# A change to a kernel

A Trainium2 kernel in raw Bass. Each change is traced through the code before it is run; then its result is given, and at the end why.

## The inputs

From the reference program:

~~~python
kernel_name = 'mk_conv_attn_hybrid_d2_conv_nhwc256_r2_672dbb'
~~~

The reference program's inputs, by name, type and shape:

~~~text
x: float32 [4, 32, 32, 128]
L0_conv_v_w: float32 [128, 256]
L0_conv_v_b: float32 [256]
L0_conv_qd_w: float32 [128, 144]
L0_conv_qd_b: float32 [144]
L0_conv_qs_w: float32 [128, 72]
L0_conv_qw_w: float32 [128, 72]
L0_conv_qw_b: float32 [72]
L0_conv_out_w: float32 [256, 128]
L0_conv_out_b: float32 [128]
L0_conv_prior: float32 [1, 1, 1, 1, 9, 2]
L0_conv_dscale: float32 [1, 1, 1, 8, 1, 1]
L1_attn_W_x: float32 [256, 128]
L1_attn_b_x: float32 [256]
L1_attn_W_slice: float32 [32, 32]
L1_attn_b_slice: float32 [32]
L1_attn_W_temp: float32 [1, 32]
L1_attn_b_temp: float32 [1]
L1_attn_W_out: float32 [128, 256]
L1_attn_b_out: float32 [128]
L1_ffn_Wr: float32 [128, 8]
L1_ffn_br: float32 [8]
L1_ffn_ln_g: float32 [8, 128]
L1_ffn_ln_b: float32 [8, 128]
L1_ffn_W1: float32 [8, 128, 512]
L1_ffn_b1: float32 [8, 512]
L1_ffn_W2: float32 [8, 512, 128]
L1_ffn_b2: float32 [8, 128]
~~~

## The kernel

This version passes the check below. Parts that the changes do not touch are left out, as marked.

~~~python
from contextlib import ExitStack
from collections import namedtuple
import concourse.bass as bass
from concourse import mybir
F32 = mybir.dt.float32
I32 = mybir.dt.int32
U32 = mybir.dt.uint32
ALU = mybir.AluOpType
ACT = mybir.ActivationFunctionType
AX = mybir.AxisListType.X
P = 128
B, HH, WW, C = 4, 32, 32, 128
N = HH * WW
NT = N // P
TILES = B * NT
G, GC, K = 8, 32, 9
NI, NU, NV = 2, 2, 3
NA = NU * NV
AK = NA * K
HALF_ROWS = 64
GRID = 32
NJ = 2
SETS = 86
SET_TILES = NI * NA
CHUNK_SETS = (18, 18, 18, 16, 16)
CHUNK = max(CHUNK_SETS)
CHUNK_FIRST = (0, 18, 36, 54, 70)
PARTS = 2
PAIRS = ((5, 4), (5, 4), (5, 4), (4, 4), (4, 4))
DEPTH = 4
AM = SETS // NJ * NV
KINDS = 2 + NU
IMAGES_GROUPS = B * G
COLS = 4 * G * K
QN = SET_TILES * G * K
COLUMN_STEPS = NT + (SET_TILES - NT) // 2
TURN_STEPS = G // 2
MAX_SCALE = 6.0
GN_GROUP = 4
HG, S, DH = 4, 32, 32
LOG_NEG_LOG_EPS = 2.625792
EPS = 1e-5
E, HID = 8, 512
HJ = HID // P
EJ = E * HJ
TOP = 2
ROWS = TOP * NT + E - 1
TURNS = (ROWS + 3) // 4
CHUNKS = (0, 8, 16, ROWS)
RING = 4
TAIL_RING = RING + 8
GROUP_SLOTS = PARTS * len(CHUNK_SETS)
SLOTS = G * GROUP_SLOTS
LAST = IMAGES_GROUPS * GROUP_SLOTS
ALL_CHUNKS = LAST // PARTS
PREP_SLOTS = 22
COLUMN_SLOTS = tuple(range(11, 11 + COLUMN_STEPS))
COLUMN, TURN, SCALE = 4, 30, 40
TURN_PREP = tuple((29 + h, TURN + h) for h in range(TURN_STEPS))
PE_PREP = ((0, 0), (4, 2), (6, 3)) + tuple((COLUMN_SLOTS[c], COLUMN + c) for c in range(COLUMN_STEPS)) + TURN_PREP
ACT_PREP = (((0, 0), (6, 3)) + tuple((COLUMN_SLOTS[c], COLUMN + c) for c in range(1, NT))
            + ((21, SCALE), (25, 27)) + TURN_PREP)
DVE_PREP = (((1, 1), (4, 2), (7, 3), (8, 20), (9, 15))
            + tuple((COLUMN_SLOTS[c], COLUMN + c) for c in range(COLUMN_STEPS))
            + ((22, SCALE), (23, 21), (24, 22), (25, 16), (26, 19), (27, 23)))
SP_PREP = ((21, 11), (33, 12))
TURN_SLOT = 8
PE_STEPS = {7: ("turn_tn",), 8: ("xpT0",), 9: ("xpT1",), 10: ("temps",), 11: ("xp0",), 13: ("xp1",),
# ... lines 69 to 71 left out
ACT_STEPS = {4: ("std",), 7: ("tnT",), 8: ("xpT0",), 9: ("xpT1",), 16: ("logits0",), 17: ("logits1",),
             18: ("logits2", "exp0"), 19: ("logits3",), 20: ("exp1",), 21: ("e0",), 22: ("e1",), 24: ("M",),
             27: ("std1",), 31: ("std2", "xt"), 34: ("exp",), 38: ("gateT",)}
DVE_STEPS = {3: ("stats",), 5: ("normalise",), 7: ("bout",), 10: ("temps",), 11: ("recip0",), 12: ("xp0",),
# ... lines 76 to 79 left out
WEIGHT_SLOT = 38
SORT_SLOT, SORT_SLOTS = 38, 12
ROW_SLOT = 50
TURN_ROWS_SLOTS = (54, 54, 55, 55, 56, 56)
TILE_SLOTS = tuple(range(57, 81))
PICK_SLOT, PICK_SLOTS = 82, 12
ADD_SLOT, ADD_SLOTS = 94, 5
LAST_SLOT = ADD_SLOT + ADD_SLOTS
assert len(TILE_SLOTS) == ROWS + 1 and len(TURN_ROWS_SLOTS) == TURNS
EVENTS = """
constants_made small_constants conv_weights_loaded weights_loaded x_first_loaded x_rest_loaded
conv_consts weights_turned ffn_turned turned_copied ln_cols_copied setup_done own_wait
x_transposed x_copied out_bias_added gn_chain channel_stats group_mean spread group_var group_std normalised
differenced columns_summed columns_biased values_copied sigmoid_done position_chain edges_taken edge_chain
weights_ready
rows_turned rows_copied values_stored rows_stored
rows_even rows_odd values_even values_odd
x_away x_within x_ready y_away y_within y_ready a_summed a_taken out_summed out_copied
projected conv_added
ln_chain ln_stats ln_std ln_recip tile_normalised tn_turned tnT_copied xpT_summed xpT_copied
temps_summed scale_chain rtemp_ready xp_summed xp_copied bout_added logits_summed logits_biased logits_done
max_chain max_done exp_done norm_chain scale_done e_turned e_copied slice_sums bdE_done M_summed M_copied
attn_out attn_added en_chain en_stats1 en_std1 en_stats2 en_std2 en_ready
xn_ready xt_turned xt_copied router_summed router_chain exp_ready gate_chain gate_done gate_turned
gateT_copied b2_summed b2_added
sort_consts rows_zeroed own_chain ranks_summed rank_chain slots_ready tiles_ready columns_ready rows_sorted
tiles_loaded_0 tiles_loaded_1 tiles_loaded_2 tiles_turned tiles_scaled
ring_0 ring_1 ring_2 ring_3 ring_4 ring_5 ring_6 ring_7 ring_8 ring_9 ring_10 ring_11
hidden_summed hidden_ready expert_summed expert_copied expert_stored rows_picked rows_added image_stored
"""
def prep_steps(table, slot):
    return [(b, step) for b in range(1, B) for when, step in table if PREP_SLOTS * (b - 1) + when == slot]
def turn_of(slot):
    return [q for q in range(TURNS) if TURN_ROWS_SLOTS[q] == slot]
def tile_of(slot):
    return [i for i in range(ROWS + 1) if TILE_SLOTS[i] == slot]
def works(b, slot):
    return [(image, at) for image, at in ((b - 2, slot + SLOTS), (b - 1, slot)) if image >= 0]
def last_of(table, slot):
    return [step for when, step in table if when < slot][-1:]
def share_of(slot, first, slots, count):
    at = slot - first
    return range(count * at // slots, count * (at + 1) // slots) if 0 <= at < slots else range(0)
def conv_attn_moe(nc, t_in, out):
    x_d = t_in["x"].rearrange("b h w c -> (b h w) c").rearrange("(b t p) c -> b p t c", t=NT, p=P)
    out_d = out.rearrange("b h w c -> (b h w) c").rearrange("(b t p) c -> b p t c", t=NT, p=P)
    with ExitStack() as ctx:
        def sb(name, shape, dt=F32):
            return ctx.enter_context(nc.sbuf_tensor(name, shape, dt))
        def sem(name):
            return ctx.enter_context(nc.semaphore(name))
# ... lines 131 to 133 left out
        rows_dram = nc.dram_tensor("set_rows", [B, P, G * KINDS * SETS], F32, kind="Internal").ap()
        sorted_dram = nc.dram_tensor("sorted_rows", [ROWS * P, C], F32, kind="Internal").ap()
        expert_dram = nc.dram_tensor("expert_rows", [ROWS * P, C], F32, kind="Internal").ap()
        values_dram = nc.dram_tensor("group_values", [B, G, N, GC], F32, kind="Internal").ap()
# ... lines 138 to 176 left out
        count = sb("count", [P, GRID])
        zeros = sb("zeros", [P, P])
        ones = sb("ones", [P, P])
        earlier = sb("earlier", [P, P])
# ... lines 181 to 187 left out
        asb = sb("asb", [P, GRID, NI, AM])
        osp = sb("osp", [P, 2, NI, NU, NJ * AM])
        REGION = 11776
        region = sb("region", [P, REGION])
        at = [0]
        def part(n):
            at[0] += n
            assert at[0] <= REGION, at[0]
            return region[:, at[0] - n:at[0]]
# ... lines 197 to 220 left out
        grid_i = early[:, 4 * G * K + 2 * pos_n:4 * G * K + 2 * pos_n + GRID].bitcast(I32)
# ... lines 222 to 281 left out
        g_w = sb("g_w", [P, TOP, NT])
        rl = sb("rl", [P, NT, E])
        top_v = sb("top_v", [P, NT, 8])
        top_i = sb("top_i", [P, NT, 8], U32)
        top_f = sb("top_f", [P, NT, 2])
        g_d = sb("g_d", [P, NT])
        g_e = sb("g_e", [P, NT])
        g_den = sb("g_den", [P, NT])
        ps = ctx.enter_context(nc.psum_tensor("ps", [P, 8, 512], F32))
        PRODUCT_BANK = (4, 0, 2, 4, 0, 2, 4, 0, 2, 0)
        POSITIONS_MADE, EARLY_CLEAR, TURN_CLEAR, EDGE_CLEAR, ALL_MADE = 9, 10, 13, 14, 22
        def pcol(bank, t):
            return ps[:, bank + t // 4, (t % 4) * P:(t % 4 + 1) * P]
        def two(bank):
            return ps[:, bank:bank + 2, :].rearrange("p a n -> p (a n)")
        def image(b):
            return x_tok[:, b * NT:(b + 1) * NT, :]
        def bank_of(b, use):
            return 6 if b < B - 1 else (6, 4, 2, 0)[use % 4]
        def hidden_bank(b, i):
            return 6 if b < B - 1 else i % 4
        def expert_bank(b, i):
            return 7 if b < B - 1 else 4 + i % 2
        def ring_of(b, i):
            size = RING if b < B - 1 else TAIL_RING
            r = i % size
            woven = (B - 1) * len(range(r, ROWS, RING)) if r < RING else 0
            return r, (b * len(range(r, ROWS, RING)) if b < B - 1 else woven) + i // size + 1
        def ring_part(r, w):
            return ring[:, r, w, :] if r < RING else tail_ring[:, r - RING, w, :]
# ... lines 312 to 314 left out
        def prep_bank(b, c):
            return 6 if b else 6 - 2 * (c % 2)
        def turn_bank(b, h):
            return 6 if b else 6 - 2 * h
        def project_bank(ig):
            return 6 if ig < IMAGES_GROUPS - 1 else 4
        def rows_of(ig):
            return rowstage[:, ig, :, :] if ig < 2 else rw[:, ig % 2, :, :]
        def wait_rows(eng, ig):
            if ig < 2:
                eng.wait_ge(s.rows_copied, 1)
            else:
                eng.wait_ge(rows_loaded[ig % 2], 16 * (ig // 2))
        def chunk_of(ch):
            cc = ch % len(CHUNK_SETS)
            return ch // len(CHUNK_SETS), CHUNK_FIRST[cc], CHUNK_SETS[cc]
        def first_column(n):
            at = n % GROUP_SLOTS
            return NV * sum(sum(PAIRS, ())[:at]), NV * PAIRS[at // PARTS][at % PARTS]
        def own_wait(eng):
            eng.sem_inc(s.own_wait, 1)
        block = ctx.enter_context(nc.Block())
        loads = {"conv": 0, "rest": 0}
        @block.sync
        def _(sp):
            def load(dst, src, which="rest"):
                loads[which] += 1
                sp.dma_start(dst, src).then_inc(s.weights_loaded if which == "rest" else s.conv_weights_loaded, 16)
            def bc(ap, n, rows=P):
                return ap.rearrange("(o n) -> o n", o=1).broadcast_to([rows, n])
            def load_conv_weights():
                nk = G * K
# ... lines 347 to 385 left out
            def store_values(b):
                sp.wait_ge(s.columns_biased, COLUMN_STEPS * b + 1)
                sp.wait_ge(s.values_copied, (NT - 1) * (b + 1))
                for g in range(G):
                    sp.dma_start(values_dram[b][g].rearrange("(t p) c -> p t c", p=P),
                                 v_sb[:, :, g * GC:(g + 1) * GC]).then_inc(s.values_stored, 16)
            def store_rows(b):
                sp.wait_ge(s.rows_copied, TURN_STEPS * (b + 1))
                sp.dma_start(rows_dram[b], rowstage.rearrange("p g r n -> p (g r n)")).then_inc(s.rows_stored, 16)
            def load_rows_of(ig):
                b, g = ig // G, ig % G
                if ig == 2 or g == 0:
                    sp.wait_ge(s.rows_stored, 16 * (b + 1))
                if ig >= 4:
                    sp.wait_ge(s.x_away, len(CHUNK_SETS) * (ig - 1))
                    sp.wait_ge(s.y_ready, NU * len(CHUNK_SETS) * (ig - 1))
                sp.dma_start(rw[:, ig % 2, :, :].rearrange("p r n -> p (r n)"),
                             rows_dram[b][:, g * KINDS * SETS:(g + 1) * KINDS * SETS])\
                  .then_inc(rows_loaded[ig % 2], 16)
            def load_values(ig):
                b, g = ig // G, ig % G
                if g == 0:
                    sp.wait_ge(s.values_stored, 16 * G * (b + 1))
                if ig >= 2:
                    sp.wait_ge(s.out_summed, ig - 1)
                for j in range(4):
                    sp.dma_start(vd[j * GRID:(j + 1) * GRID, ig % 2, :, :].rearrange("p x c -> p (x c)"),
                                 values_dram[b][g].rearrange("(y x) c -> y (x c)", x=GRID))\
                      .then_inc(values_loaded[ig % 2], 16)
            def store_image(b):
                sp.wait_ge(s.rows_added, TOP * NT * (b + 1))
                sp.dma_start(out_d[b], image(b)).then_inc(s.image_stored, 16)
            def load_weights(b, i):
# ... lines 419 to 425 left out
                if r == RING:
                    sp.wait_ge(s.out_summed, IMAGES_GROUPS)
                e = sp.value_load(owner_no[0:1, i:i + 1], min_val=0, max_val=E - 1)
                sp.dma_start(ring_part(r, 0), t_in["L1_ffn_W1"][bass.ds(e, 1), :, :].rearrange("e d h -> d (e h)"))\
# ... lines 430 to 433 left out
            def load_rows(b):
                sp.wait_ge(s.rows_sorted, 16 * TOP * NT * (b + 1))
                for q in range(3):
                    sp.dma_start(rows_in[:, CHUNKS[q]:CHUNKS[q + 1], :],
                                 sorted_dram.rearrange("(i p) c -> p i c", p=P)[:, CHUNKS[q]:CHUNKS[q + 1], :])\
                      .then_inc(tiles_loaded[q], 16)
            def store_rows_out(b, q):
                sp.wait_ge(s.expert_copied, ROWS * b + CHUNKS[q + 1])
                if b:
                    sp.wait_ge(s.rows_picked, 16 * TOP * NT * b)
                sp.dma_start(expert_dram.rearrange("(i p) c -> p i c", p=P)[:, CHUNKS[q]:CHUNKS[q + 1], :],
                             rows_out[:, CHUNKS[q]:CHUNKS[q + 1], :]).then_inc(s.expert_stored, 16)
# ... lines 446 to 460 left out
            def side(b, slot):
                if b == 0:
                    for image_no, step in prep_steps(SP_PREP, slot):
                        if step == 11:
                            store_values(image_no)
                        else:
                            store_rows(image_no)
                for b_, at in works(b, slot):
                    work(b_, at)
# ... lines 470 to 489 left out
        def _(pl):
# ... lines 491 to 495 left out
            def block_diagonal(m, size, done):
                v = m[:, :].rearrange("p (a c) -> p a c", c=size)
                pl.affine_select(out=v, in_=v, compare_op=ALU.is_ge, fill=0.0, base=0,
                                 pattern=[[-size, P // size], [0, size]], channel_multiplier=1)\
                  .then_inc(s.constants_made, 1)
                pl.wait_ge(s.constants_made, done + 1)
                pl.affine_select(out=v, in_=v, compare_op=ALU.is_ge, fill=0.0, base=size - 1,
                                 pattern=[[size, P // size], [0, size]], channel_multiplier=-1)\
                  .then_inc(s.constants_made, 1)
# ... lines 505 to 509 left out
            pl.iota(row_i[:, :], pattern=[[0, 2]], base=0, channel_multiplier=1).then_inc(s.constants_made, 1)
            pl.iota(grid_i, pattern=[[1, GRID]], base=0, channel_multiplier=0).then_inc(s.constants_made, 1)
            pl.memset(vbias[:, :], 0.0).then_inc(s.constants_made, 1)
            pl.memset(turn_flat.rearrange("p (m n) -> p m n", n=HALF_ROWS)[:, :, AK:HALF_ROWS], 0.0)\
# ... lines 514 to 536 left out
            def sort_rows(b, m):
                c, t = m // NT, m % NT
                if m == 0:
                    pl.wait_ge(s.slots_ready, b + 1)
                    pl.wait_ge(s.xn_ready, b + 1)
                    pl.wait_ge(s.rows_zeroed, 16)
                    for q in range(3):
                        if b:
                            pl.wait_ge(tiles_loaded[q], 16 * b)
                pl.indirect_dma_start(sorted_dram,
                                      bass.IndirectOffsetOnAxis(ap=row_no[:, m:m + 1], axis=0),
                                      xn_tok[:, t, :], None).then_inc(s.rows_sorted, 16)
            def pick_rows(b, m):
                if m == 0:
                    pl.wait_ge(s.expert_stored, 16 * 3 * (b + 1))
                    if b:
                        pl.wait_ge(s.rows_added, TOP * NT * b)
                pl.indirect_dma_start(picked[:, m, :], None, expert_dram,
                                      bass.IndirectOffsetOnAxis(ap=row_no[:, m:m + 1], axis=0))\
                  .then_inc(s.rows_picked, 16)
            def side(b, slot):
                for b_, at in works(b, slot):
                    for m in share_of(at, SORT_SLOT, SORT_SLOTS, TOP * NT):
                        sort_rows(b_, m)
                    for m in share_of(at, PICK_SLOT, PICK_SLOTS, TOP * NT):
                        pick_rows(b_, m)
            def y_distances(ch):
                ig, first, sets = chunk_of(ch)
                if first == 0:
                    wait_rows(pl, ig)
                if ch >= DEPTH:
                    pl.wait_ge(s.a_summed, PARTS * (ch - DEPTH + 1))
                pl.tensor_tensor(ysb[:, ch % DEPTH, 0:sets, NU - 1, :],
                                 rows_of(ig)[:, 1, first:first + sets].rearrange("p (s o) -> p s o", o=1)
                                 .broadcast_to([P, sets, GRID]),
                                 count[:, :].rearrange("p (o q) -> p o q", o=1).broadcast_to([P, sets, GRID]),
                                 ALU.subtract).then_inc(s.y_away, 1)
            def weigh(ch):
                ig, first, sets = chunk_of(ch)
                pl.wait_ge(s.y_within, ch + 1)
                for u in range(NU):
                    pl.tensor_tensor(ysb[:, ch % DEPTH, 0:sets, u, :], ysb[:, ch % DEPTH, 0:sets, NU - 1, :],
                                     rows_of(ig)[:, 2 + u, first:first + sets].rearrange("p (s o) -> p s o", o=1)
                                     .broadcast_to([P, sets, GRID]), ALU.mult).then_inc(s.y_ready, 1)
            pl.wait_ge(s.small_constants, 2)
            y_distances(0)
# ... lines 583 to 597 left out
        def _(pe):
# ... lines 599 to 652 left out
            def query(bank, t):
                first = 256 * (t // NV) + t % NV
                return pe.matmul(ps[0:SETS, bank, 0:COLS],
                                 xwide[:, first:first + NV * SETS].rearrange("p (s r) -> p s r", r=NV)[:, :, 0],
                                 wq[:, :], start=True, stop=True)
            def turn_weights():
                pe.wait_ge(s.weights_loaded, 16 * loads["rest"])
                pe.wait_ge(s.group_std, 2)
                for h in range(2):
                    pe.transpose(ps[:, 6, h * P:(h + 1) * P], wx_raw[:, h, :], ident[:, :])
                    last = pe.transpose(ps[:, 6, (2 + h) * P:(3 + h) * P], wout_raw[:, h * P:(h + 1) * P], ident[:, :])
                last.then_inc(s.weights_turned, 1)
                pe.transpose(ps[:, 7, 0:P], ws_raw, ident[:, :])
                pe.transpose(ps[:, 7, P:P + E], lng, ident[0:E, 0:E])
                pe.transpose(ps[:, 7, P + E:P + 2 * E], lnb, ident[0:E, 0:E])
                pe.transpose(ps[:, 7, 2 * P:2 * P + EJ], b1_raw, ident[0:EJ, 0:EJ]).then_inc(s.ffn_turned, 1)
            def products(n):
                ch, at = n // PARTS, n % GROUP_SLOTS
                bank = PRODUCT_BANK[at]
                pairs = PAIRS[at // PARTS][n % PARTS]
                before = sum(PAIRS[at // PARTS][:n % PARTS])
                for q in range(pairs):
                    for j in range(NJ):
                        col = (before + q) * NJ + j
                        for i in range(NI):
                            rows = slice(HALF_ROWS * i, HALF_ROWS * i + HALF_ROWS)
                            last = pe.matmul(ps[64 * j:64 * j + 64, bank + i, NV * GRID * q:NV * GRID * (q + 1)],
                                             ysb[rows, ch % DEPTH, col, :, :].rearrange("p u y -> p (u y)"),
                                             xsb[rows, ch % DEPTH, col, :, :].rearrange("p v x -> p (v x)"),
                                             start=True, stop=True,
                                             skip_group_check=True)
                last.then_inc(s.a_summed, 1)
            def contract(ig):
                pe.wait_ge(values_loaded[ig % 2], 16 * 4 * (ig // 2 + 1))
                pe.wait_ge(s.a_taken, GROUP_SLOTS * (ig + 1))
                xs = GRID // 4
                for k in range(xs):
                    for d in range(4):
                        for j in range(4):
                            rows, jc = slice(32 * j, 32 * j + 32), (j + d) % 4
                            x = jc * xs + k
                            last = pe.matmul(ps[32 * jc:32 * jc + 32, j, 0:NI * AM], vd[rows, ig % 2, x, :],
                                             asb[rows, x, :, :].rearrange("p i n -> p (i n)"),
                                             start=(k == 0), stop=(k == xs - 1), skip_group_check=True)
                last.then_inc(s.out_summed, 1)
            def project(ig):
                pe.wait_ge(s.out_copied, 4 * (ig + 1))
                for t in range(NT):
                    last = pe.matmul(pcol(project_bank(ig), t), osp[:, ig % 2, t // 4, t // 2 % 2, t % 2 * P:(t % 2 + 1) * P],
                                     outw[:, ig % G, :], start=True, stop=True)
                last.then_inc(s.projected, 1)
            def wait_for_prepared(b, step):
# ... lines 705 to 710 left out
                elif step < TURN:
                    c = step - COLUMN
                    pe.wait_ge(s.columns_biased, COLUMN_STEPS * b + c + 1)
                    if c:
                        pe.wait_ge(s.values_copied, (NT - 1) * b + min(c, NT - 1))
                else:
                    pe.wait_ge(s.rows_copied, TURN_STEPS * b + step - TURN + 1)
# ... lines 718 to 746 left out
            def wait_for_banks(b, slot):
# ... lines 748 to 757 left out
                for image_no, at in works(b, slot):
# ... lines 759 to 762 left out
                    for i in last_of([(TILE_SLOTS[i], i) for i in range(ROWS + 1)], at):
                        pe.wait_ge(s.hidden_ready, ROWS * image_no + min(i + 1, ROWS))
                        pe.wait_ge(s.expert_copied, ROWS * image_no + i)
            def attend(b, step):
# ... lines 767 to 890 left out
            def turn_rows(b, q):
                pe.wait_ge(tiles_loaded[q // 2], 16 * (b + 1))
                pe.wait_ge(s.b2_added, b + 1)
                if q >= 2:
                    pe.wait_ge(s.tiles_scaled, TURNS * b + q - 1)
                for i in range(4 * q, min(4 * q + 4, ROWS)):
                    last = pe.transpose(ps[:, 6 + q % 2, i % 4 * P:(i % 4 + 1) * P], rows_in[:, i, :], ident[:, :])
                last.then_inc(s.tiles_turned, 1)
# ... lines 899 to 913 left out
            def finish(b, i):
                r, _ = ring_of(b, i)
                pe.wait_ge(s.hidden_ready, ROWS * b + i + 1)
                if b < B - 1:
                    if i:
                        pe.wait_ge(s.expert_copied, ROWS * b + i)
                elif i >= 2:
                    pe.wait_ge(s.expert_copied, ROWS * b + i - 1)
                for j in range(HJ):
                    last = pe.matmul(ps[:, expert_bank(b, i), 0:C], hT[:, i % 2, j, :],
                                     ring_part(r, 1)[:, j * P:(j + 1) * P], start=(j == 0), stop=(j == HJ - 1))
                last.then_inc(s.expert_summed, 1)
            def tile(b, i):
                if i < ROWS:
                    hidden(b, i)
                if i:
                    finish(b, i - 1)
            def work(b, slot):
                for step in PE_STEPS.get(slot, ()):
                    attend(b, step)
                for q in turn_of(slot):
                    turn_rows(b, q)
                for i in tile_of(slot):
                    tile(b, i)
            def side(b, slot):
                if b == 0:
                    for image_no, step in prep_steps(PE_PREP, slot):
                        prepare(image_no, step)
                    if slot == TURN_SLOT:
                        turn_weights()
                for b_, at in works(b, slot):
                    work(b_, at)
# ... lines 946 to 949 left out
            for n in range(LAST):
                ig, at = n // GROUP_SLOTS, n % GROUP_SLOTS
                b, g, slot, ch = ig // G, ig % G, n % SLOTS, n // PARTS
                if at == 1 and ig >= 2:
                    pe.wait_ge(s.conv_added, ig - 1)
                elif at == 3 and g == 0 and ig:
                    pe.wait_ge(s.conv_added, ig)
                side(b, slot)
                if at == 2 and g == 0 and ig:
                    wait_for_banks(b, slot + 1)
                    project(ig - 1)
                if n % PARTS == 0:
                    pe.wait_ge(s.x_ready, NV * (ch + 1))
                    pe.wait_ge(s.y_ready, NU * (ch + 1))
                if n < 3:
                    pe.wait_ge(s.rows_copied, 2 if n == 0 else TURN_STEPS)
                elif at == 9:
                    pe.wait_ge(s.a_taken, n - 1)
                else:
                    pe.wait_ge(s.a_taken, n - 2)
                if ig and at == 1:
                    pe.wait_ge(s.out_copied, 4 * (ig - 1) + 2)
                elif ig and at == 2:
                    pe.wait_ge(s.out_copied, 4 * ig)
                products(n)
                if at == 0 and ig:
                    if ig >= 2 and (ig - 1) % G:
                        wait_for_banks(b, slot + 1)
                        project(ig - 2)
                    contract(ig - 1)
            wait_for_banks(B - 1, SLOTS)
            project(IMAGES_GROUPS - 2)
            contract(IMAGES_GROUPS - 1)
# ... lines 983 to 987 left out
        def _(act):
            act.wait_ge(s.small_constants, 1)
            def prepare(b, step):
                if step == 0:
                    act.wait_ge(s.x_transposed, b + 1)
                    act.activation(xnorm, two(6), ACT.Copy).then_inc(s.x_copied, 1)
                elif step == 3:
                    act.wait_ge(s.group_var, b + 1)
                    act.activation(gn_std[:, :], ps[:, 7, 0:1], ACT.Sqrt, bias=eps_col[:, :]).then_inc(s.group_std, 1)
                elif step < COLUMN + NT:
                    c = step - COLUMN
                    if c == 1 and b:
                        act.wait_ge(s.values_stored, 16 * G * b)
                    act.wait_ge(s.columns_summed, COLUMN_STEPS * b + c + 1)
# ... lines 1002 to 1012 left out
                else:
# ... lines 1014 to 1017 left out
                    if b == 1 and h == 0:
                        act.wait_ge(s.x_away, 2 * len(CHUNK_SETS))
                        act.wait_ge(s.y_ready, 2 * NU * len(CHUNK_SETS))
                    act.activation(rowstage[:, 2 * h:2 * h + 2, :, :].rearrange("p g r n -> p g (r n)"),
                                   ps[:, bank:bank + 2, 0:KINDS * SETS], ACT.Copy).then_inc(s.rows_copied, 1)
            def turn_weights():
                act.wait_ge(s.weights_turned, 1)
                act.activation(wxT[:, :], ps[:, 6, 0:256], ACT.Copy).then_inc(s.turned_copied, 1)
                act.activation(woutT[:, :, :].rearrange("p h c -> p (h c)"), ps[:, 6, 256:512], ACT.Copy)\
                   .then_inc(s.turned_copied, 1)
                act.wait_ge(s.ffn_turned, 1)
                act.activation(lnbT[:, :], ps[:, 7, P + E:P + 2 * E], ACT.Copy).then_inc(s.ln_cols_copied, 1)
                act.activation(lngT[:, :], ps[:, 7, P:P + E], ACT.Copy).then_inc(s.ln_cols_copied, 1)
                act.activation(ws_bd[:, :], ps[:, 7, 0:P], ACT.Copy).then_inc(s.ln_cols_copied, 1)
                act.activation(b1_turned[:, :], ps[:, 7, 2 * P:2 * P + EJ], ACT.Copy).then_inc(s.ln_cols_copied, 1)
            def x_edges(ch):
                act.wait_ge(s.x_away, ch + 1)
                away = xsb[:, ch % DEPTH, 0:chunk_of(ch)[2], NV - 1, :]
                act.activation(away, away, ACT.Relu, bias=1.0, scale=-1.0).then_inc(s.x_within, 1)
            def x_ramp(ch, v):
                act.wait_ge(s.x_within, ch + 1)
                sets = chunk_of(ch)[2]
                act.activation(xsb[:, ch % DEPTH, 0:sets, v, :], xsb[:, ch % DEPTH, 0:sets, NV - 1, :], ACT.Relu,
                               bias=pick[:, v:v + 1], scale=-1.0).then_inc(s.x_ready, 1)
            def spread_out(ig):
                act.wait_ge(s.out_summed, ig + 1)
                if ig >= 2:
                    act.wait_ge(s.projected, ig - 1)
                for m in range(4):
                    j, u = m // 2, m % 2
                    act.activation(osp[:, ig % 2, :, u, :].rearrange("p i (q r) -> p i q r", r=NA)
                                   [:, :, :, NV * j:NV * j + NV],
                                   ps[:, m, 0:NI * AM].rearrange("p (i q v) -> p i q v", i=NI, v=NV),
                                   ACT.Copy).then_inc(s.out_copied, 1)
            def attend(b, step):
                if step == "std":
                    act.wait_ge(s.ln_stats, b + 1)
                    act.activation(f_sd[:, :], f_mv[:, :, 1], ACT.Sqrt, bias=eps_col[:, :]).then_inc(s.ln_std, 1)
                elif step == "tnT":
                    act.wait_ge(s.tn_turned, b + 1)
                    act.activation(tnT, two(bank_of(b, 0)), ACT.Copy).then_inc(s.tnT_copied, 1)
                elif step in ("xpT0", "xpT1"):
                    h = int(step[-1])
                    act.wait_ge(s.xpT_summed, 2 * b + h + 1)
                    act.activation(xpT[:, h, :], two(bank_of(b, 1 + h)), ACT.Identity, bias=bx_col[:, h:h + 1])\
                       .then_inc(s.xpT_copied, 1)
                elif step[:-1] == "logits":
                    i = int(step[-1])
                    h, c = i // 2, i % 2
                    act.wait_ge(s.logits_summed, 4 * b + i + 1)
                    act.activation(eT[:, h, c * 512:(c + 1) * 512], ps[:, bank_of(b, 6 + i), :], ACT.Identity,
                                   bias=bslice_col[:, :]).then_inc(s.logits_biased, 1)
                elif step in ("exp0", "exp1"):
                    soften(b, int(step[-1]))
                elif step in ("e0", "e1"):
                    h = int(step[-1])
                    act.wait_ge(s.e_turned, 2 * b + h + 1)
                    act.activation(e_tok[:, :, h * P:(h + 1) * P],
                                   two(bank_of(b, 10 + h)).rearrange("p (t c) -> p t c", t=NT),
                                   ACT.Copy).then_inc(s.e_copied, 1)
                elif step == "M":
                    act.wait_ge(s.M_summed, b + 1)
                    act.wait_ge(s.scale_done, b + 1)
                    for h in range(2):
                        act.activation(Msb[:, h, :], ps[:, bank_of(b, 13), h * P:(h + 1) * P], ACT.Copy,
                                       scale=a_sc[:, h:h + 1]).then_inc(s.M_copied, 1)
                elif step == "std1":
                    act.wait_ge(s.en_stats1, b + 1)
                    act.activation(f_sd[:, :], norms[:, :, 1], ACT.Sqrt, bias=eps_col[:, :]).then_inc(s.en_std1, 1)
                elif step == "std2":
                    act.wait_ge(s.en_stats2, b + 1)
                    act.activation(f_sd[:, :], norms[:, :, 3], ACT.Sqrt, bias=eps_col[:, :]).then_inc(s.en_std2, 1)
                elif step == "xt":
                    act.wait_ge(s.xt_turned, b + 1)
                    act.activation(xtT, two(bank_of(b, 15)), ACT.Copy).then_inc(s.xt_copied, 1)
                elif step == "exp":
                    act.wait_ge(s.router_chain, (2 * NT + 2) * (b + 1))
                    act.activation(g_e[:, :], g_d[:, :], ACT.Exp).then_inc(s.exp_ready, 1)
                elif step == "gateT":
                    bank = bank_of(b, 18)
                    act.wait_ge(s.gate_turned, b + 1)
                    act.activation(gateT, ps[0:E, bank:bank + 2, :].rearrange("p a n -> p (a n)"), ACT.Copy)\
                       .then_inc(s.gateT_copied, 1)
            def soften(b, h):
                act.wait_ge(s.max_done, 2 * b + h + 1)
                act.activation(eT[:, h, :], eT[:, h, :], ACT.Exp, bias=a_nmax[:, h:h + 1],
                               accum_out=a_sum[:, h:h + 1]).then_inc(s.exp_done, 1)
            def gelu(b, i):
                act.wait_ge(s.hidden_summed, ROWS * b + i + 1)
                act.wait_ge(s.columns_ready, b + 1)
                if i >= 2:
                    act.wait_ge(s.expert_summed, ROWS * b + i - 1)
                for j in range(HJ):
                    last = act.activation(hT[:, i % 2, j, :], ps[:, hidden_bank(b, i), j * P:(j + 1) * P], ACT.Gelu,
                                          bias=b1_col[:, i, j:j + 1])
                last.then_inc(s.hidden_ready, 1)
            def work(b, slot):
                for step in ACT_STEPS.get(slot, ()):
                    attend(b, step)
                for i in tile_of(slot):
                    if i < ROWS:
                        gelu(b, i)
            def side(b, slot):
                if b == 0:
                    for image_no, step in prep_steps(ACT_PREP, slot):
                        prepare(image_no, step)
                    if slot == TURN_SLOT:
                        turn_weights()
                for b_, at in works(b, slot):
                    work(b_, at)
            for _, step in ACT_PREP:
                if step < TURN + 2 or step == SCALE:
                    prepare(0, step)
            act.wait_ge(s.small_constants, 7)
# ... lines 1132 to 1136 left out
            for n in range(LAST):
                ch, part_no = n // PARTS, n % PARTS
                side(n // SLOTS, n % SLOTS)
                if ch + 2 < ALL_CHUNKS:
                    if part_no == 0:
                        x_edges(ch + 2)
                        x_ramp(ch + 2, 0)
                    else:
                        x_ramp(ch + 2, 1)
                        x_ramp(ch + 2, 2)
                if n % GROUP_SLOTS == 0 and n:
                    spread_out(n // GROUP_SLOTS - 1)
            spread_out(IMAGES_GROUPS - 1)
            for slot in range(LAST_SLOT + 1):
                side(B, slot)
        @block.vector
        def _(dve):
            def chain(sem, ins, value):
                ins.then_inc(sem, 1)
                dve.wait_ge(sem, value)
            def along(a, n):
                return a.rearrange("p (m o) -> p m o", o=1).broadcast_to([P, a.shape[1], n])
            def across(a, n):
                return a.rearrange("p (o m) -> p o m", o=1).broadcast_to([P, n, a.shape[1]])
            def small_constants():
                dve.memset(width_col[:, :], float(WW + 1))
                dve.memset(eps_col[:, :], EPS).then_inc(s.small_constants, 1)
                dve.wait_ge(s.constants_made, POSITIONS_MADE)
                dve.tensor_copy(count[:, :], grid_i).then_inc(s.small_constants, 1)
                dve.tensor_scalar(row_i[:, 1:2], row_i[:, 0:1], HALF_ROWS - 1, None, ALU.bitwise_and)
                dve.tensor_scalar(pos_i[:, 0, :], pos_i[:, 0, :], WW - 1, None, ALU.bitwise_and)
                chain(s.small_constants, dve.tensor_scalar(pos_i[:, 1, :], pos_i[:, 1, :], 5, None,
                                                           ALU.logical_shift_right), 3)
                dve.tensor_copy(row_f[:, :], row_i[:, 1:2])
                chain(s.small_constants, dve.tensor_copy(pos[:, :, :], pos_i), 4)
                dve.tensor_scalar(pos[:, :, :], pos[:, :, :], 1.0, None, ALU.add)
                for a in range(1, NA):
                    last = dve.tensor_scalar(past[:, a - 1:a], row_f[:, :], float(a * K), None, ALU.is_ge)
# ... lines 1175 to 1181 left out
            def sort_constants():
                dve.wait_ge(s.small_constants, 2)
                dve.tensor_scalar(full_tiles[:, :], count[:, 0:E], float(P), None, ALU.mult)
                dve.tensor_tensor(before_e[:, :, :], along(count[:, 0:E], E), across(count[:, 0:E], E), ALU.is_gt)
            def conv_constants():
                nk = G * K
# ... lines 1188 to 1190 left out
                for d in range(2):
                    last = dve.tensor_tensor(
                        qbias[:, d * nk:(d + 1) * nk].rearrange("p (g k) -> p g k", g=G),
                        bd_raw.rearrange("p (g k d) -> p d g k", g=G, d=2)[:, d, :, :],
                        prior_b[:, :, d].rearrange("p (o k) -> p o k", o=1).broadcast_to([P, G, K]), ALU.add)
                last.then_inc(s.conv_consts, 1)
                chain(s.conv_consts, dve.tensor_copy(
                    qbias[:, 2 * nk:3 * nk].rearrange("p (g k) -> p g k", g=G),
                    dscale_b[:, :].rearrange("p (g o) -> p g o", o=1).broadcast_to([P, G, K])), 3)
            def prepare(b, step):
# ... lines 1201 to 1232 left out
                elif step == 16:
                    dve.tensor_tensor(image(b), image(b), outb_b[:, :].rearrange("p (o c) -> p o c", o=1)
                                      .broadcast_to([P, NT, C]), ALU.add).then_inc(s.out_bias_added, 1)
                elif step < COLUMN + COLUMN_STEPS:
                    c = step - COLUMN
# ... lines 1238 to 1255 left out
            def take_query(bank, t):
                return dve.tensor_tensor(q_all[:, :, :, t // NA, t % NA, :],
                                         ps[0:SETS, bank, 0:COLS].rearrange("p (q g k) -> p q g k", q=4, g=G),
                                         qbias[0:SETS, :].rearrange("p (q g k) -> p q g k", q=4, g=G), ALU.add)
            part_of = lambda q: q_all[:, q, :, :, :, :].rearrange("p g i a k -> p g i (a k)")
            def find_places(b, step):
# ... lines 1262 to 1274 left out
                else:
# ... lines 1276 to 1279 left out
                    for d in range(2):
                        last = dve.tensor_scalar(turn_in[0:SETS, :, d, :, 0:AK], part_of(d), -1.0, float(WW),
                                                 ALU.max, ALU.min)
                    chain(s.position_chain, last, 3 * b + 3)
            def edge_weights(b, d):
                w = q_flat[:, 3 * QN:4 * QN]
                if d == 0:
                    dve.wait_ge(s.edges_taken, b + 1)
                    chain(s.edge_chain, dve.scalar_tensor_tensor(w, q_flat[:, 0:QN], 1.0, w, ALU.min, ALU.mult), b + 1)
                    return
                for u in range(NU):
                    half = slice(u * NV * K, (u + 1) * NV * K)
                    for i in range(NI):
                        last = dve.scalar_tensor_tensor(
                            turn_in[0:SETS, :, 2 + u, i, half],
                            part_of(1)[:, :, i, half], 1.0, part_of(3)[:, :, i, half], ALU.min, ALU.mult)
                last.then_inc(s.weights_ready, 1)
            def turn_weights():
                dve.wait_ge(s.ln_cols_copied, 4)
                dve.tensor_tensor(ws_bd[:, :], ws_bd[:, :], head_mask[:, :], ALU.mult)
                dve.wait_ge(s.weights_loaded, 16 * loads["rest"])
                dve.tensor_scalar(wt_bd[:, :], head_mask[:, :], wt_col[:, :], None, ALU.mult)
                dve.tensor_scalar(bslice_col[:, :], bslice_raw[:, :], -LOG_NEG_LOG_EPS, None, ALU.add)\
                   .then_inc(s.setup_done, 1)
            def x_distances(ch):
                ig, first, sets = chunk_of(ch)
                if first == 0:
                    wait_rows(dve, ig)
                if ch >= DEPTH:
                    dve.wait_ge(s.a_summed, PARTS * (ch - DEPTH + 1))
                dve.tensor_tensor(xsb[:, ch % DEPTH, 0:sets, NV - 1, :],
                                  rows_of(ig)[:, 0, first:first + sets].rearrange("p (s o) -> p s o", o=1)
                                  .broadcast_to([P, sets, GRID]),
                                  count[:, :].rearrange("p (o q) -> p o q", o=1).broadcast_to([P, sets, GRID]),
                                  ALU.subtract).then_inc(s.x_away, 1)
            def y_ramp(ch):
                sets = chunk_of(ch)[2]
                dve.wait_ge(s.y_away, ch + 1)
                v = ysb[:, ch % DEPTH, 0:sets, NU - 1, :]
                dve.tensor_scalar(v, v, 0.0, 1.0, ALU.max, ALU.min).then_inc(s.y_within, 1)
            def take(n):
                bank = PRODUCT_BANK[n % GROUP_SLOTS]
                first, m = first_column(n)
                dve.wait_ge(s.a_summed, n + 1)
                if n % GROUP_SLOTS == 0 and n:
                    dve.wait_ge(s.out_summed, n // GROUP_SLOTS)
                dve.tensor_copy(asb[:, :, :, first:first + m].rearrange("p x i m -> p i x m"),
                                ps[:, bank:bank + 2, 0:GRID * m].rearrange("p i (m x) -> p i x m", x=GRID))\
                   .then_inc(s.a_taken, 1)
            def conv_add(ig):
                b = ig // G
                dve.wait_ge(s.projected, ig + 1)
                dve.wait_ge(s.conv_added, ig)
                dve.wait_ge(s.out_bias_added, B if b else 1)
                dve.tensor_tensor(image(b), image(b), two(project_bank(ig)).rearrange("p (t c) -> p t c", t=NT), ALU.add)\
                   .then_inc(s.conv_added, 1)
            def attend(b, step):
# ... lines 1337 to 1357 left out
                elif step == "bout":
                    dve.wait_ge(s.tile_normalised, b + 1)
                    dve.tensor_tensor(img, img, boutb_b[:, :].rearrange("p (o c) -> p o c", o=1)
                                      .broadcast_to([P, NT, C]), ALU.add).then_inc(s.bout_added, 1)
                elif step == "temps":
                    dve.wait_ge(s.temps_summed, b + 1)
# ... lines 1364 to 1455 left out
            def find_top(b):
                RC = 2 * NT + 2
# ... lines 1458 to 1462 left out
                for t in range(NT):
                    dve.max(top_v[:, t, :], rl[:, t, :]).then_inc(s.router_chain, 1)
                dve.wait_ge(s.router_chain, RC * b + 1 + NT)
                own_wait(dve)
# ... lines 1467 to 1488 left out
            def find_rows(b):
                RC = 9
# ... lines 1491 to 1514 left out
            def find_columns(b, step):
                CC = 5
# ... lines 1517 to 1536 left out
            def scale_rows(b, q):
                if q == 0:
                    dve.wait_ge(s.columns_ready, b + 1)
                dve.wait_ge(s.tiles_turned, TURNS * b + q + 1)
                for i in range(4 * q, min(4 * q + 4, ROWS)):
                    last = dve.tensor_scalar(xsT[:, i, :], ps[:, 6 + q % 2, i % 4 * P:(i % 4 + 1) * P],
                                             scale_col[:, i:i + 1], shift_col[:, i:i + 1], ALU.mult, ALU.add)
                last.then_inc(s.tiles_scaled, 1)
            def copy_rows(b, i):
                dve.wait_ge(s.expert_summed, ROWS * b + i + 1)
                dve.tensor_copy(rows_out[:, i, :], ps[:, expert_bank(b, i), 0:C]).then_inc(s.expert_copied, 1)
            def add_rows(b, m):
                c, t = m // NT, m % NT
                if m == 0:
                    dve.wait_ge(s.rows_picked, 16 * TOP * NT * (b + 1))
                    dve.wait_ge(s.b2_added, b + 1)
                if c:
                    dve.wait_ge(s.rows_added, TOP * NT * b + t + 1)
                x1 = x_tok[:, b * NT + t, :]
                dve.scalar_tensor_tensor(x1, picked[:, m, :], g_w[:, c, t:t + 1], x1, ALU.mult, ALU.add)\
                   .then_inc(s.rows_added, 1)
            def work(b, slot):
                for step in DVE_STEPS.get(slot, ()):
                    attend(b, step)
                for q in turn_of(slot):
                    scale_rows(b, q)
                for i in tile_of(slot):
                    if i:
                        copy_rows(b, i - 1)
                for m in share_of(slot, ADD_SLOT, ADD_SLOTS, TOP * NT):
                    add_rows(b, m)
            def side(b, slot):
                if b == 0:
                    for image_no, step in prep_steps(DVE_PREP, slot):
                        prepare(image_no, step)
                    if slot == TURN_SLOT:
                        turn_weights()
                for b_, at in works(b, slot):
                    work(b_, at)
# ... lines 1576 to 1586 left out
            for n in range(LAST):
                ig, at, ch = n // GROUP_SLOTS, n % GROUP_SLOTS, n // PARTS
                if n % PARTS == 0:
                    if ch + 3 < ALL_CHUNKS:
                        x_distances(ch + 3)
                    if ch + 2 < ALL_CHUNKS:
                        y_ramp(ch + 2)
                side(ig // G, n % SLOTS)
                if at == 0 and ig >= 2 and (ig - 1) % G:
                    conv_add(ig - 2)
                elif at == 2 and ig and ig % G == 0:
                    conv_add(ig - 1)
                take(n)
            conv_add(IMAGES_GROUPS - 2)
            conv_add(IMAGES_GROUPS - 1)
            for slot in range(LAST_SLOT + 1):
                side(B, slot)
def kernel(**inputs):
    import numpy as _np
    import concourse.bacc as _bacc
    from concourse import mybir as _mybir
    from concourse.bass_utils import run_bass_kernel_spmd as _run
    nc = _bacc.Bacc("TRN2", target_bir_lowering=False, num_devices=1)
    arrays, aps = {}, {}
    for name, value in inputs.items():
        a = _np.ascontiguousarray(value)
        arrays[f"in_{name}"] = a
        aps[name] = nc.dram_tensor(f"in_{name}", a.shape, _mybir.dt.from_np(a.dtype), kind="ExternalInput").ap()
    shape = arrays["in_x"].shape
    out = nc.dram_tensor("out_0", shape, _mybir.dt.float32, kind="ExternalOutput").ap()
# ... lines 1617 to 1620 left out
~~~

## The check

Each version is built for the chip and then run in the instruction-level simulator with its race detector on. The run must end, and the outputs must be finite and agree with the reference within bounds. A version can fail by a data race, a semaphore race, a deadlock, NaN or inf, wrong values, a read of memory that it has not written, or a refusal by the build. The simulator fills memory that was never written with NaN and refuses most reads of bytes that still belong to an earlier tile.

## Change 1, to the kernel above

~~~diff
--- before.py
+++ after.py
@@ -288,6 +288,7 @@
         g_e = sb("g_e", [P, NT])
         g_den = sb("g_den", [P, NT])
         ps = ctx.enter_context(nc.psum_tensor("ps", [P, 8, 512], F32))
+        grid_ps, unit_ps = ps[:, 4, 512 - GRID:512], ps[:, 5, 512 - GRID:512]
         PRODUCT_BANK = (4, 0, 2, 4, 0, 2, 4, 0, 2, 0)
         POSITIONS_MADE, EARLY_CLEAR, TURN_CLEAR, EDGE_CLEAR, ALL_MADE = 9, 10, 13, 14, 22
         def pcol(bank, t):
@@ -1162,6 +1163,8 @@
                 dve.memset(width_col[:, :], float(WW + 1))
                 dve.memset(eps_col[:, :], EPS).then_inc(s.small_constants, 1)
                 dve.wait_ge(s.constants_made, POSITIONS_MADE)
+                dve.memset(unit_ps, 1.0)
+                dve.tensor_copy(grid_ps, grid_i)
                 dve.tensor_copy(count[:, :], grid_i).then_inc(s.small_constants, 1)
                 dve.tensor_scalar(row_i[:, 1:2], row_i[:, 0:1], HALF_ROWS - 1, None, ALU.bitwise_and)
                 dve.tensor_scalar(pos_i[:, 0, :], pos_i[:, 0, :], WW - 1, None, ALU.bitwise_and)
@@ -1310,13 +1313,14 @@
                 dve.tensor_tensor(xsb[:, ch % DEPTH, 0:sets, NV - 1, :],
                                   rows_of(ig)[:, 0, first:first + sets].rearrange("p (s o) -> p s o", o=1)
                                   .broadcast_to([P, sets, GRID]),
-                                  count[:, :].rearrange("p (o q) -> p o q", o=1).broadcast_to([P, sets, GRID]),
+                                  grid_ps.rearrange("p (o q) -> p o q", o=1).broadcast_to([P, sets, GRID]),
                                   ALU.subtract).then_inc(s.x_away, 1)
             def y_ramp(ch):
                 sets = chunk_of(ch)[2]
                 dve.wait_ge(s.y_away, ch + 1)
                 v = ysb[:, ch % DEPTH, 0:sets, NU - 1, :]
-                dve.tensor_scalar(v, v, 0.0, 1.0, ALU.max, ALU.min).then_inc(s.y_within, 1)
+                dve.scalar_tensor_tensor(v, v, 0.0, unit_ps.rearrange("p (o q) -> p o q", o=1)
+                                         .broadcast_to([P, sets, GRID]), ALU.max, ALU.min).then_inc(s.y_within, 1)
             def take(n):
                 bank = PRODUCT_BANK[n % GROUP_SLOTS]
                 first, m = first_column(n)
~~~

### Trace

1. The hunks in order.
   - `grid_ps` and `unit_ps` name columns 480..511 of PSUM banks 4 and 5, 128 partitions, fp32.
   - `small_constants` gains a VectorE `memset(unit_ps, 1.0)` and `tensor_copy(grid_ps, grid_i)`, with no increment of their own.
   - `x_distances` takes its second operand from `grid_ps` (bank 4) instead of `count`. The `x_away` increment stays.
   - `y_ramp` becomes `scalar_tensor_tensor` with `unit_ps` (bank 5) as second tensor. The `y_within` increment stays.

2. Are the operands legal? Each changed instruction has one SBUF tensor (`rows_of(ig)` or `v`) and one PSUM tensor. The Trainium skill's PSUM page allows VectorE at most one PSUM tensor input. The new writes are 4-byte fp32, as that page requires, and GpSimd still reads `count` in `y_distances`. Shapes: [P, 32] viewed as [P, 1, 32] and broadcast to [P, sets, 32] matches `v`. Legal.

3. Are the values the same? `(v max 0.0) min 1.0` equals the old clamp. `grid_i` is int32 0..31, exact in fp32, and is read after `dve.wait_ge(s.constants_made, POSITIONS_MADE)`, as the adjacent `count` copy does. Arithmetic is unchanged.

4. Do the bytes survive? `products` writes `NV * GRID * q : NV * GRID * (q + 1)`. With `pairs` = 5 the last q = 4 ends at 96*5 = 480, exactly below the constants. `query` writes 0:COLS with COLS = 4*8*9 = 288. The row copy reads 0:KINDS*SETS = 344. `contract` uses banks 0..3. `two(6)` is banks 6 and 7. `start=True` clears bits, never data. Parts of `prepare` are left out, so its other bank 4/5 writes are not all visible.

5. What about the full-bank uses? `project_bank(31)` = 4 overwrites all of banks 4 and 5, but only after the loop. `bank_of(3, ...)` and `expert_bank(3, i)` reach banks 4 and 5 only through `side(B, slot)`. The last `x_distances` is chunk 159, issued at n = 312, so later destruction does not matter.

6. Is the first write visible to the later VectorE reads? The following `count` copy and `chain(..., 3)` and `chain(..., 4)` are on the same strict-FIFO engine, with completion waits on later instructions, long before `x_distances(0)`. No stale-read suspicion remains here.

7. Disjoint columns do not separate a bank. Can TensorE write bank 4 while VectorE reads `grid_ps`? Take n = 2 on VectorE: `x_distances(4)` waits `a_summed >= 2*(4-4+1) = 2`, then reads bank 4; `y_ramp(3)` follows and reads bank 5. Both come before `take(2)`.
   TensorE at n = 3: `PRODUCT_BANK[3]` = 4, so banks 4 and 5 are written. Its waits are `a_taken >= n - 2 = 1`; the `x_ready`/`y_ready` waits were made at n = 2, for chunk 1 (6 and 4). Chunk 1's distances preceded the VectorE loop's n = 2 work. None of these waits covers `x_distances(4)`. Conversely `a_summed >= 2` covers only products 0 and 1. The two are unordered.

8. A middle trip, n = 10. VectorE's `x_distances(8)` waits `a_summed >= 10`, meaning products 0..9. TensorE's product 10, bank 4, waits `a_taken >= 8` and `x_ready >= 18`, chunk 5 only. `x_distances(8)` runs after `take(9)`, outside both waits. At n = 6, `x_distances(6)` waits `a_summed >= 6`, while product 6 in bank 4 needs `a_taken >= 4`. The overlap recurs in every group.

9. Could quadrants save it? Products write partitions `64*j:64*j+64` for j = 0, 1, so all four quadrants. The constants span all 128 partitions. Same bank and same quadrant every time.

10. Before the change, VectorE touched banks 4 and 5 here only through `take(n)`, ordered by `a_summed >= n + 1` and by TensorE's `a_taken` wait before reuse of the bank. The distance and ramp instructions were SBUF only. The new reads carry no such pair of waits. The PSUM page says two engines on one bank and quadrant collide even at disjoint columns, with wrong reads as a result.

11. A nearby place: `wait_rows` for ig < 2 needs only `rows_copied >= 1`, while `turn_bank(0, 1)` = 4 is copied by ScalarE afterwards. A VectorE read of `grid_ps` can meet that read as well; the exact head order is left out.

12. Weighing: values, shapes, legality and byte ranges hold, and no wait was added and every increment stays, so no deadlock. What fails first is an unordered VectorE read of bank 4 or 5 against TensorE product writes, present from the first group. The forecast is a PSUM bank conflict reported as a data race; the residual doubt is whether the detector judges by bank or only by bytes.

Verdict before the run: it fails with a data race (chance of passing: 22 in 100).

### Result

The version failed with a data race.

~~~text
PsumBankConflict: PSUM bank conflict (core 0): DVE READ(ps) and the earlier PE WRITE(ps) both use PSUM bank 4, partitions 0-31, and nothing orders them: the earlier instruction is PE instruction #42 and engine DVE is only synchronized with PE instructions through #38.
Prior Instruction I-3288 :  PE Matmult out=[dt.float32@ps_set+2306:[[4096, 128], [1, 86]]] in=[dt.float32@ident_set:[[128, 86], [1, 86]], dt.float32@region_set+8968:[[11776, 86], [1, 128]]] start_tensor_calc=True stop_tensor_calc=True is_transpose=True tile_size=(128, 128) tile_position=(0, 0) 
Current Instruction I-18918 : DVE TensorTensor wait:S[rows_copied]>=1 out=[dt.float32@xsb_set+64:[[6912, 128], [96, 18], [1, 32]]] in=[dt.float32@ring_set:[[4096, 128], [1, 18], [0, 32]], dt.float32@ps_set+2528:[[4096, 128], [0, 18], [1, 32]]] op=AluOpType.subtract  update:S[x_away]++1
~~~

## Trying a fix

The message sets DVE's `TensorTensor`, which reads `grid_ps` at 2528 = 4*512 + 480, against PE instruction #42, a transpose at 2306 = 4*512 + 258. DVE waited only for `rows_copied` >= 1 and knows PE through #38. `turn_bank(0, 1)` is 4, so #42 likely belongs to the second row turn. The `grid_ps` operand in `x_distances` set it off. Step 11 saw the weak wait, though against ScalarE; steps 7 and 8 found the same slip against `products`. Both sites need order in both directions. `rows_copied` >= 2 ends the head's turns of banks 4 and 5. Before each bank-4 product, PE must wait for the reads of all even steps up to n. Later reads already follow `take(n)`. No bank is free, so moving the constants to another bank is no cure.

~~~diff
--- before.py
+++ after.py
@@ -973,4 +973,7 @@
                 elif ig and at == 2:
                     pe.wait_ge(s.out_copied, 4 * ig)
+                if PRODUCT_BANK[at] == 4:
+                    pe.wait_ge(s.x_away, min(ch + 4, ALL_CHUNKS))
+                    pe.wait_ge(s.y_within, min(ch + 3, ALL_CHUNKS))
                 products(n)
                 if at == 0 and ig:
@@ -1309,4 +1312,6 @@
                 if first == 0:
                     wait_rows(dve, ig)
+                    if ig == 0:
+                        dve.wait_ge(s.rows_copied, 2)
                 if ch >= DEPTH:
                     dve.wait_ge(s.a_summed, PARTS * (ch - DEPTH + 1))
~~~

VectorE's reads at even step n now precede the next bank-4 product, and the `a_summed` wait of `take` puts that product before later reads. Those reads need products only through n - 1, so the PE waits should close no cycle; the counts stop at 160. What remains is risk from left-out lines: a side step that relies on deeper PE lookahead, or an early write over columns 480 to 511. Passing is more likely than not. Chance of passing: 77 in 100.

The patched version passed the check.

The run confirms that the added waits order the reported read and let the kernel finish without deadlock; the patched version was not run on a chip. It cures the fault and keeps both PSUM operands. In return, TensorE's bank-4 products now wait for VectorE's reads. No run tested a wait alone, so the product waits are argued from code. That #42 is the second row turn rests on a left-out TensorE body. That the first `y_ramp`, which reads bank 5, comes after the new `rows_copied` wait rests on VectorE's left-out head.

## Why change 1 failed

The rule that decides the case is the one of the Trainium skill's PSUM page: two engines on one bank × quadrant collide even at disjoint columns, so every such pair needs order. In the kernel before the change the short wait of `wait_rows` was enough, because `count` and the copied rows of groups 0 and 1 are in SBUF. A chip would be harmed whenever the accesses overlap: that page gives `PSUM_COLLISION` and wrong data for colliding reads (not run).

The trace in hindsight. The forecast was right. Steps 7 and 8 decided it with a sound mechanism, an unordered VectorE constant read against TensorE writes in one bank, and their waits recount correctly. The checker stopped earlier, though.

Step 12 is false in "What fails first is an unordered VectorE read of bank 4 or 5 against TensorE product writes": the reported write is a transpose (`is_transpose=True`), met by `x_distances(0)`.

Step 11 found that place and its wait, `rows_copied >= 1`, but named ScalarE's copy as the partner and not the TensorE write. It noted that the head order is left out.

The result settles step 12's doubt: disjoint columns of one bank are reported. No run reported the product pairs of steps 7 and 8; the patched version orders them together with the set-up pair.

To carry over. When constants move into unused columns of a PSUM bank, check their first write and every read of them against every other engine's use of that whole bank and quadrant, starting with set-up transposes before the main loop; free columns protect only the bytes.
